# A change to a kernel

A Trainium2 kernel in raw Bass. Each change is traced through the code before it is run; then its result is given, and at the end why.

## The inputs

The reference program's inputs, by name, type and shape:

~~~text
L0_attn_a_x: float32 [4, 1024, 256]
L0_attn_a_norm_w: float32 [256]
L0_attn_a_in_proj_w: float32 [1024, 256]
L0_attn_a_conv_w: float32 [512, 1, 4]
L0_attn_a_conv_b: float32 [512]
L0_attn_a_x_proj_w: float32 [48, 512]
L0_attn_a_dt_proj_w: float32 [512, 16]
L0_attn_a_dt_proj_b: float32 [512]
L0_attn_a_A_log: float32 [512, 16]
L0_attn_a_D_param: float32 [512]
L0_attn_a_out_proj_w: float32 [256, 512]
L0_attn_b_wq: float32 [256, 256]
L0_attn_b_wk: float32 [256, 256]
L0_attn_b_wv: float32 [256, 256]
L0_attn_b_wo: float32 [256, 256]
L0_attn_b_Aq: float32 [256, 8]
L0_attn_b_Bq: float32 [8, 256]
L0_attn_b_Av: float32 [256, 8]
L0_attn_b_Bv: float32 [8, 256]
L0_ffn_fast_b: float32 [16, 16]
L0_ffn_w_fc: float32 [1024, 256]
L0_ffn_w_proj: float32 [256, 1024]
L0_ffn_u: float32 [1024, 16]
L0_ffn_v: float32 [16, 256]
L0_ffn_gate: float32 []
L1_attn_a_W_qkv: float32 [768, 256]
L1_attn_a_b_qkv: float32 [768]
L1_attn_b_ln1_w: float32 [256]
L1_attn_b_ln1_b: float32 [256]
L1_attn_b_q_w: float32 [256, 256]
L1_attn_b_q_b: float32 [256]
L1_attn_b_k_w: float32 [256, 256]
L1_attn_b_k_b: float32 [256]
L1_attn_b_v_w: float32 [256, 256]
L1_attn_b_v_b: float32 [256]
L1_attn_b_o_w: float32 [256, 256]
L1_attn_b_o_b: float32 [256]
L1_attn_b_ln2_w: float32 [256]
L1_attn_b_ln2_b: float32 [256]
L1_attn_b_fc_w: float32 [1024, 256]
L1_attn_b_fc_b: float32 [1024]
L1_attn_b_proj_w: float32 [256, 1024]
L1_attn_b_proj_b: float32 [256]
L1_ffn_gate_w: float32 [256, 8]
L1_ffn_gate_bias: float32 [8]
L1_ffn_w_gate: float32 [8, 256, 128]
L1_ffn_w_up: float32 [8, 256, 128]
L1_ffn_w_down: float32 [8, 128, 256]
L1_ffn_sw_gate: float32 [256, 256]
L1_ffn_sw_up: float32 [256, 256]
L1_ffn_sw_down: float32 [256, 256]
~~~

## The kernel

This version passes the check below. Parts that the changes do not touch are left out, as marked.

~~~python
from contextlib import ExitStack
import numpy as np
import concourse.bass as bass
from concourse import mybir
from concourse.alu_op_type import AluOpType as ALU
F32 = mybir.dt.float32
BF16 = mybir.dt.bfloat16
ACT = mybir.ActivationFunctionType
AX = mybir.AxisListType
P = 128
B, L, D = 4, 1024, 256
T = B * L
TILES = T // P
GT = 4
G = TILES // GT
GN = GT * P
# ... lines 17 to 19 left out
HB = HID // P
class Ctx:
    def __init__(self, nc, ins, stack):
        self.nc, self.ins, self.stack, self.stage = nc, ins, stack, ""
        self.x = self.keep("x", [P, TILES * D])
        self.ident = self.keep("ident", [P, P])
        self.prepared = {}
        self.x_loaded = [nc.alloc_semaphore(f"x_loaded{i}") for i in range(3)]
    def keep(self, name, shape, dt=F32):
        return self.stack.enter_context(self.nc.sbuf_tensor(name, shape, dt))
# ... lines 30 to 33 left out
class Local:
# ... lines 35 to 37 left out
        self.stack = ExitStack().__enter__()
# ... lines 39 to 45 left out
    def sb(self, name, shape, dt=F32):
        return self.stack.enter_context(self.nc.sbuf_tensor(f"{self.stage}_{name}", shape, dt))
    def ps(self, name, shape, dt=F32):
        return self.stack.enter_context(self.nc.psum_tensor(f"{self.stage}_{name}", shape, dt))
    def sem(self, name):
        self.sems.append(self.nc.alloc_semaphore(f"{self.stage}_{name}"))
        return self.sems[-1]
# ... lines 53 to 57 left out
        self.ve = s.sb("var_eps", [P, GT])
        self.rstd = s.sb("rstd", [P, GT])
        self.half = s.sb("minus_half", [P, GT])
# ... lines 61 to 89 left out
    def normalise(self, dve, g, first=False):
        dve.wait_ge(self.rstd_ready, g + 1)
        if not first:
            dve.wait_ge(self.xn_used, g)
        for j in range(GT):
            dve.tensor_scalar(self.xn[:, j, :], self.c.x_tile(self.tile(g, j)), self.mv[:, j, 0:1],
                              self.rstd[:, j:j + 1], ALU.subtract, ALU.mult).then_inc(self.xn_ready, 1)
    def transposes(self, pe, g, first=False):
# ... lines 98 to 131 left out
    def normalise(self, dve, g, z_of, first=False):
        dve.wait_ge(self.rstd_ready, g + 1)
        for j in range(GT):
            dve.tensor_scalar(z_of(j), self.c.x_tile(self.tile(g, j)), self.mv[:, j, 0:1],
                              self.rstd[:, j:j + 1], ALU.subtract, ALU.mult).then_inc(self.z_ready, 1)
        dve.wait_ge(self.r2_ready, g + 1)
        if not first:
            dve.wait_ge(self.xn_used, g)
        for j in range(GT):
            dve.wait_ge(self.z_ready, g * GT + j + 1)
            dve.tensor_scalar(self.xn[:, j, :], z_of(j), self.r2[:, j:j + 1], None, ALU.mult).then_inc(self.xn_ready, 1)
# ... lines 143 to 149 left out
RING = 4
# ... lines 151 to 157 left out
def stage_mamba(c):
    nc = c.nc
    bc = nc.dram_tensor("mamba_bc", (2 * NS, T), F32, kind="Internal").ap()
# ... lines 161 to 192 left out
        def sem(n):
            return S[n]
# ... lines 195 to 211 left out
                    sp.dma_start(dst, src).then_inc(sem("loaded"), 16)
# ... lines 213 to 307 left out
                pe.wait_ge(sem("loaded"), 16 * 7)
# ... lines 309 to 445 left out
                act.wait_ge(sem("loaded"), 16 * 7)
# ... lines 447 to 511 left out
                dve.wait_ge(sem("loaded"), 16 * 7)
# ... lines 513 to 528 left out
def prepare_ffn(c):
# ... lines 530 to 534 left out
    with Local(c, "ffnprep") as s:
# ... lines 536 to 538 left out
        half = s.sb("half", [P, HB + KD])
# ... lines 540 to 551 left out
        loaded, small_loaded = s.sem("loaded"), s.sem("small_loaded")
        step, uf_ready, uf_scaled = s.sem("step"), s.sem("uf_ready"), s.sem("uf_scaled")
        tern_ready, tr_ready, tr_used = s.sem("tern_ready"), s.sem("tr_ready"), s.sem("tr_used")
        diag_ready, scale_filled = s.sem("diag_ready"), s.sem("scale_filled")
        rows = [(wfc[:, b, :], hi[:, b, 0:D], D) for b in range(HB)] + \
# ... lines 557 to 793 left out
AH, AD = 16, 16
PARTS = 6
KS = PARTS * AD
KM = KS + 2
Q_TILES = L // P
HG = 4
QUADS = AH // HG
VP = 32
BLOCKS = 2 * QUADS
# ... lines 803 to 811 left out
def stage_attn(c):
    nc = c.nc
    with Local(c, "attn") as s:
# ... lines 815 to 827 left out
        qT = s.sb("qT", [KM, 2, AH, 512], BF16)
        kT = s.sb("kT", [KM, AH, L], BF16)
        v = s.sb("v", [P, Q_TILES, AH, AD])
        vh = s.sb("vh", [P, 2, HG, Q_TILES, VP])
# ... lines 832 to 838 left out
        rec = s.sb("rec", [P, 2, GT, HG])
# ... lines 840 to 845 left out
        def sem(n):
            return S[n]
# ... lines 848 to 860 left out
        for step in range(-LEAD, KSTEPS + 3):
# ... lines 862 to 873 left out
        RING = items
        with nc.Block() as block:
# ... lines 876 to 879 left out
                    sp.dma_start(w[:, :, i * D:(i + 1) * D], c.ins[n].rearrange("(k p) n -> p k n", p=P)).then_inc(sem("loaded"), 16)
                sp.dma_start(wo[:, :, :], c.ins["attn_wo"].rearrange("(k p) n -> p k n", p=P)).then_inc(sem("loaded"), 16)
                for i, n in enumerate("qv"):
                    sp.dma_start(loraA[:, i, :], c.ins[f"attn_A{n}T"]).then_inc(sem("loaded"), 16)
                    sp.dma_start(loraB[:, i, :], c.ins[f"attn_B{n}"]).then_inc(sem("loaded"), 16)
# ... lines 885 to 892 left out
            def _(pe):
# ... lines 894 to 943 left out
                def values(b, step):
                    n, first, last = block_of(step)
                    half, q = n % 2, n // 2
                    kt, at, size = STEPS[step % PER]
                    pe.wait_ge(sem("exp_ready"), b * (KSTEPS * HG) + step * HG + HG + START["exp_ready"])
                    if first:
                        pe.wait_ge(sem("vh_ready"), b * QUADS + q + 1 + START["vh_ready"])
                        pe.wait_ge(sem("ov_ready"), b * BLOCKS + n + 1)
                    for j in range(HG):
                        mm = pe.matmul(banks[j * VP:(j + 1) * VP, 6 + half, at - half * 512:at - half * 512 + size],
                                       vh[:, q % 2, j, kt, :], probs[step % 2][:, j, 0:size], start=first, stop=last,
                                       skip_group_check=True)
                    mm.then_inc(sem("pv_done"), 1)
# ... lines 957 to 961 left out
                def turn(b, n):
                    at_ring = slot(b, ("turn", n))
                    pe.wait_ge(sem("ov_ready"), b * BLOCKS + n + 1 + START["ov_ready"])
                    for t in range(GT):
                        mm = pe.transpose(banks[:, at_ring, t * P:(t + 1) * P],
                                          ov[:, n % 2 * 512 + t * P:n % 2 * 512 + (t + 1) * P], c.ident[:, :])
                    mm.then_inc(sem("ring_filled"), 1)
                def heads(b):
# ... lines 970 to 983 left out
                pe.sem_inc(sem("pv_done"), START["pv_done"])
                pe.wait_ge(sem("loaded"), 16 * 10)
# ... lines 986 to 994 left out
                    pe.wait_ge(sem("ov_ready"), b * BLOCKS + START["ov_ready"])
# ... lines 996 to 1053 left out
                        pool.wait_ge(sem("pv_done"), b * KSTEPS + (q - 1) * PER + START["pv_done"])
# ... lines 1055 to 1065 left out
            def _(act):
                def evac(b, t, i):
                    act.wait_ge(sem("stT_filled"), (b * Q_TILES + t) * 4 + i + 1)
                    rows = KS if i < 2 else KM
                    heads8 = slice(i % 2 * 8, i % 2 * 8 + 8)
                    if i < 2:
                        dst = qT[0:rows, t // GT, heads8, t % GT * P:(t % GT + 1) * P]
                    else:
                        dst = kT[0:rows, heads8, t * P:(t + 1) * P]
# ... lines 1075 to 1088 left out
                        act.wait_ge(sem("pv_done"), b * KSTEPS + step - 1 + START["pv_done"])
                    act.activation(probs[step % 2][:, j, 0:size], banks[:, SLOTS + (step * HG + j) % SLOTS, 0:size], ACT.Exp, scale=AD ** -0.5)\
                       .then_inc(sem("exp_ready"), 1)
                def copy_sums(b, n):
                    act.wait_ge(sem("pv_done"), b * KSTEPS + starts(n + 1) + START["pv_done"])
                    turned = AT["turn", n - 2] if n >= 2 else AT["turn", n + BLOCKS - 2] - RING
                    act.wait_ge(sem("ring_used"), b * RING + turned + 1 + START["ring_used"])
                    act.copy(ov[:, n % 2 * 512:(n % 2 + 1) * 512], banks[:, 6 + n % 2, :]).then_inc(sem("ov_ready"), 1)
                def heads(b):
                    for step in range(KSTEPS + 2):
                        for j in range(HG):
                            if step < KSTEPS:
                                exps(b, step, j)
                        for n in range(BLOCKS):
                            if step == starts(n + 1) + 1:
                                copy_sums(b, n)
                for n in ("evac_act", "exp_ready", "oT_ready", "ov_ready"):
                    act.sem_inc(sem(n), START[n])
                act.wait_ge(sem("loaded"), 16 * 10)
# ... lines 1108 to 1130 left out
            def _(dve):
                def rotate(b, t):
# ... lines 1133 to 1136 left out
                    qk = banks[:, at, :].rearrange("p (h d) -> p h d", d=AD)
# ... lines 1138 to 1141 left out
                    for e in range(2):
                        last = dve.tensor_tensor(rb2[:, :, :, e], qk2[:, :, :, 1 - e],
# ... lines 1144 to 1171 left out
                def block_max(b, n):
                    half, N0 = n % 2, b * BLOCKS + n
# ... lines 1174 to 1185 left out
                def normalise(b, n):
                    q, half, item = n // 2, n % 2, AT["turn", n]
                    dve.wait_ge(sem("ring_filled"), b * RING + item + 1)
                    oo = banks[:, item % SLOTS, :].rearrange("p (t j d) -> p t j d", j=HG, d=VP)
                    dve.reciprocal(rec[:, half, :, :], oo[:, :, :, AD]).then_inc(sem("rec_ready"), 1)
                    dve.wait_ge(sem("rec_ready"), b * BLOCKS + n + 1)
                    dve.tensor_tensor(o[:, half * GT:half * GT + GT, q * (HG * AD):(q + 1) * (HG * AD)].rearrange("p t (j d) -> p t j d", d=AD),
                                      oo[:, :, :, 0:AD], rec[:, half, :, :].unsqueeze(3).to_broadcast((P, GT, HG, AD)), ALU.mult)\
                       .then_inc(sem("ring_used"), 1)
                def heads(b):
# ... lines 1196 to 1214 left out
                dve.wait_ge(sem("loaded"), 16 * 10)
# ... lines 1216 to 1245 left out
NH, HDIM = 16, 16
SEQ = B
LIN_SCALE = HDIM ** -0.5 * SEQ ** -0.5
def stage_lin(c):
    nc = c.nc
    with Local(c, "lin") as s:
# ... lines 1252 to 1254 left out
        qkv = s.sb("qkv", [P, 2, SEQ, 3, D])
        score = s.sb("score", [P, SEQ, SEQ * NH])
        qk = s.sb("qk", [P, 2, SEQ * D])
# ... lines 1258 to 1260 left out
        loaded, qkv_filled, qkv_copied, biased = s.sem("loaded"), s.sem("qkv_filled"), s.sem("qkv_copied"), s.sem("biased")
# ... lines 1262 to 1264 left out
        def walk(engine, one):
            one(0, 0, False, True, True)
            with engine.Fori(0, (G - 4) // 2) as m:
                one(m * 2 + 1, 1, True, True, True)
                one(m * 2 + 2, 0, True, True, True)
            one(G - 3, 1, True, True, True)
            one(G - 2, 0, True, True, False)
            one(G - 1, 1, True, False, False)
        x4 = c.x[:, :].rearrange("p (q n) -> p q n", q=SEQ)
        with nc.Block() as block:
# ... lines 1275 to 1347 left out
            def _(dve):
                def scores(g, slot, first=False):
# ... lines 1350 to 1361 left out
                def products(g, slot, first=False):
# ... lines 1363 to 1365 left out
                    for q in range(SEQ):
                        for t in range(SEQ):
                            last = dve.tensor_tensor(pv[:, q, t * D:(t + 1) * D].rearrange("p (h d) -> p h d", d=HDIM),
# ... lines 1369 to 1396 left out
SB_ = 2
ROUTED_SCALE = 2.5
TOP_K = 2
SLOT_TILES = T * TOP_K // P + E
ROW = D + 1
# ... lines 1402 to 1410 left out
def prepare_moe(c):
    return {"we": c.keep("moe_we", [P, E, WE]), "ws": c.keep("moe_ws", [P, KD, 2, SB_, P]), "wsd": c.keep("moe_wsd", [P, SB_, D]),
# ... lines 1413 to 1415 left out
            "xd": {n: c.nc.dram_tensor(f"moe_slots_{n}", (SLOT_TILES * P, ROW), F32, kind="Internal").ap() for n in ("moe1", "moe2")},
            "yd": c.nc.dram_tensor("moe_rows", (TOP_K * T, D), F32, kind="Internal").ap(),
            "loaded": c.nc.alloc_semaphore("moe_loaded"), "pad_loaded": c.nc.alloc_semaphore("moe_pad_loaded"),
            "xd_padded": c.nc.alloc_semaphore("moe_xd_padded")}
MOE_LOADS = 4 * KD + 8
def load_moe_weights(c, sp):
# ... lines 1422 to 1433 left out
    sp.dma_start(w["order"][:, :], c.ins["moe_order"].to_broadcast((P, E))).then_inc(w["loaded"], 16)
    sp.dma_start(w["count"][:, :, :], c.ins["moe_count"]).then_inc(w["loaded"], 16)
    sp.dma_start(w["ids"][:, :, :], c.ins["moe_ids"]).then_inc(w["loaded"], 16)
    sp.dma_start(w["starts"][:, :], c.ins["moe_starts"].to_broadcast((P, SLOT_TILES))).then_inc(w["loaded"], 16)
    sp.wait_ge(w["pad_loaded"], 16)
    for n in ("moe1", "moe2"):
        sp.dma_start(w["xd"][n].rearrange("(n p) d -> p n d", p=P),
                     w["pad"][:, :].unsqueeze(1).to_broadcast((P, SLOT_TILES, ROW))).then_inc(w["xd_padded"], 16)
def stage_moe(c, name, out=None):
# ... lines 1443 to 1447 left out
    with Local(c, name) as s:
        st = s.sb("bn_stats", [P, TILES, 6])
        mv = s.sb("moments", [P, TILES, 2])
        ve = s.sb("var_eps", [P, TILES])
        rstd = s.sb("rstd", [P, TILES])
        half = s.sb("minus_half", [P, GT])
        eps = s.sb("eps", [P, GT])
        xr = s.sb("rows", [P, TILES, ROW])
# ... lines 1456 to 1460 left out
        tmp = s.sb("masked", [P, TILES, E])
# ... lines 1462 to 1472 left out
        slot = s.sb("slot", [P, E, TILES])
# ... lines 1474 to 1477 left out
        which = s.sb("which", [1, SLOT_TILES])
# ... lines 1479 to 1501 left out
        first_added, both_added, stored = s.sem("first_added"), s.sem("both_added"), s.sem("stored")
        def xT_at(k, at, n):
            return xT[:, k * T + at:k * T + at + n]
        with ExitStack() as banks:
            def ps(n, shape):
                return banks.enter_context(nc.psum_tensor(f"{name}_{n}", shape, F32))
# ... lines 1508 to 1514 left out
            with nc.Block() as block:
                @block.sync
                def _(sp):
                    def load(i):
                        sp.dma_start(xg[:, i % XRING, :], xd[i * P:(i + 1) * P, :]).then_inc(xg_loaded[i % XRING], 16)
# ... lines 1520 to 1531 left out
                    if out is not None:
                        for g in range(G):
                            b, v = g // 2, g % 2
                            sp.wait_ge(both_added, g * GT + GT)
                            sp.dma_start(out[b, v * GN:(v + 1) * GN, :].rearrange("(n p) d -> p n d", p=P),
                                         c.x[:, g * GT * D:(g + 1) * GT * D].rearrange("p (n d) -> p n d", d=D)).then_inc(stored, 16)
                        sp.wait_ge(stored, 16 * G)
                @block.gpsimd
                def _(pool):
                    pool.memset(half[:, :], -0.5).then_inc(half_ready, 1)
                    pool.memset(eps[:, :], EPS).then_inc(half_ready, 1)
                    pool.wait_ge(half_ready, 2)
                    for g in range(G):
                        at = slice(g * GT, (g + 1) * GT)
                        pool.wait_ge(moments_ready, g * GT + GT)
                        pool.tensor_tensor(ve[:, at], mv[:, at, 1], eps[:, :], ALU.add).then_inc(eps_added, 1)
                        pool.wait_ge(eps_added, g + 1)
                        pool.tensor_tensor(rstd[:, at], ve[:, at], half[:, :], ALU.pow).then_inc(rstd_ready, 1)
# ... lines 1550 to 1570 left out
                def _(pe):
# ... lines 1572 to 1587 left out
                    def up(n):
                        g, b, to = n // SB_, n % SB_, units[n % 2]
# ... lines 1590 to 1641 left out
                    def h_T(rnd, r):
                        pe.wait_ge(h2_ready, rnd * XRING + r + 1)
                        pe.transpose(htp[r % 2], h2[:, r % 2, :], c.ident[:, :]).then_inc(hT_filled, 1)
# ... lines 1645 to 1656 left out
                    def round_(rnd, first=False, last=False):
                        up_at, down_at = weights_at(rnd)
                        for r in range(XRING):
                            if r < XRING - 1:
                                rows_T(rnd, r + 1)
                            elif not last:
                                rows_T(rnd + 1, 0)
                            gate_up(rnd, r, up_at[r])
                            if not (first and r < 1):
                                h_T(rnd if r >= 1 else rnd - 1, (r - 1) % XRING)
                            if not (first and r < Y_LAG):
                                rows_down(rnd if r >= Y_LAG else rnd - 1, (r - Y_LAG) % XRING, down_at[r], first)
# ... lines 1669 to 1678 left out
                def _(act):
                    def copy_out(g):
                        act.wait_ge(tr_ready, g + 1)
                        for k in range(KD):
                            act.copy(xT_at(k, g * GN, GN), trp[:, k, :]).then_inc(xT_ready, 1)
# ... lines 1684 to 1694 left out
                    def rows_T(rnd, r):
                        act.wait_ge(xgT_filled, rnd * XRING + r + 1)
                        act.copy(xgT[:, r % 2, :], xgp[r % 2]).then_inc(xgT_ready, 1)
# ... lines 1698 to 1700 left out
                    def round_(rnd, last=False):
                        for r in range(XRING):
                            if r < XRING - 1:
                                rows_T(rnd, r + 1)
                            elif not last:
                                rows_T(rnd + 1, 0)
                            rows_silu(rnd, r)
# ... lines 1708 to 1712 left out
                def _(dve):
# ... lines 1714 to 1725 left out
                    def normalise(g):
                        dve.wait_ge(rstd_ready, g + 1)
                        for t in range(g * GT, (g + 1) * GT):
                            dve.tensor_scalar(xr[:, t, 0:D], c.x_tile(t), mv[:, t, 0:1], rstd[:, t:t + 1], ALU.subtract,
                                              ALU.mult).then_inc(xn_ready, 1)
# ... lines 1731 to 1788 left out
                    def table():
# ... lines 1790 to 1796 left out
                        for to, src in ((tab[:, 0:ROUNDS, 0, :], by_round), (tab[:, 0:ROUNDS, 1, Y_LAG:], by_round[:, :, 0:XRING - Y_LAG]),
                                        (tab[:, 1:ROUNDS + 1, 1, 0:Y_LAG], by_round[:, :, XRING - Y_LAG:])):
                            dve.tensor_scalar(to, src, -1.0, float(WE), ALU.add, ALU.mult).then_inc(tab_ready, 1)
# ... lines 1800 to 1841 left out
                    def round_(rnd, first=False, second=False):
                        for r in range(XRING):
                            rows_h(rnd, r)
                            if not (first and r < 1):
                                rows_hT(rnd if r >= 1 else rnd - 1, (r - 1) % XRING)
                            if not (first and r < Y_LAG):
                                rows_y(rnd if r >= Y_LAG else rnd - 1, (r - Y_LAG) % XRING, first or (second and r < Y_LAG))
# ... lines 1849 to 1863 left out
                            dve.wait_ge(first_added, t + 1)
                            dve.scalar_tensor_tensor(c.x_tile(t), xr[:, t, 0:D], w[:, 1, t:t + 1], c.x_tile(t), ALU.mult,
                                                     ALU.add).then_inc(both_added, 1)
MH, MD = 16, 16
# ... lines 1868 to 1876 stand in the diff
        w0 = s.sb("w0", [P, KD, 3 * D])
        w = s.sb("w", [P, KD, 3 * D])
        b0 = s.sb("b0", [P, 3 * D])
        bias = s.sb("bias", [P, 3 * D])
        ln = s.sb("ln", [P, KD, 4])
        qkv = s.sb("qkv", [P, GT, 3 * D])
        low = s.sb("low", [P, GT, 2 * D])
        expo = s.sb("expo", [P, GT, 2 * D])
        qp = s.ps("qp", [P, 2, 1024])
        loaded, w_ready, biasp_ready, bias_ready = s.sem("loaded"), s.sem("w_ready"), s.sem("biasp_ready"), s.sem("bias_ready")
        qkv_filled, qkv_biased, low_ready, exp_ready, qkv_ready = (s.sem("qkv_filled"), s.sem("qkv_biased"), s.sem("low_ready"),
                                                                   s.sem("exp_ready"), s.sem("qkv_ready"))
        with nc.Block() as block:
            @block.sync
            def _(sp):
                sp.dma_start(w0[:, :, :], c.ins["mix_wT"].rearrange("(k p) n -> p k n", p=P)).then_inc(loaded, 16)
                sp.dma_start(b0[:, :], c.ins["mix_b"].to_broadcast((P, 3 * D))).then_inc(loaded, 16)
# ... lines 1894 to 1903 stand in the diff
                    pe.wait_ge(norm.xT_ready, g * KD + KD)
                    for j in range(GT):
                        if not (first and j < 2):
                            pe.wait_ge(qkv_biased, g * GT + j - 1)
# ... lines 1908 to 1913 left out
                for n, size in ((0, 512), (512, 256)):
                    for k in range(KD):
                        mm = pe.matmul(qp[:, 0, n:n + size], ln[:, k, 1:2].to_broadcast((P, P)), w0[:, k, n:n + size],
# ... lines 1917 to 1922 left out
                with pe.Fori(1, G) as g:
                    norm.transposes(pe, g)
                    project(g)
            @block.gpsimd
            def _(pool):
# ... lines 1928 to 1935 stand in the diff
            def _(act):
                def exps(g, first=False):
                    for j in range(GT):
                        act.wait_ge(low_ready, g * GT + j + 1)
                        if not first:
                            act.wait_ge(qkv_ready, g * GT - GT + j + 1)
                        act.activation(expo[:, j, :], low[:, j, :], ACT.Exp).then_inc(exp_ready, 1)
                norm.copy_out(act, 0)
                exps(0, first=True)
                with act.Fori(1, G) as g:
                    norm.copy_out(act, g, qkv_filled, g * GT)
# ... lines 1947 to 1967 stand in the diff
                dve.wait_ge(loaded, 48)
                for k in range(KD):
                    dve.tensor_scalar(w[:, k, :], w0[:, k, :], ln[:, k, 0:1], None, ALU.mult).then_inc(w_ready, 1)
                norm.normalise(dve, 0, z_tiles(0), first=True)
# ... lines 1972 to 1975 left out
                norm.normalise(dve, 1, z_tiles(1))
                take(0, first=True)
                elu(0)
                with dve.Fori(1, G - 1) as g:
                    norm.moments(dve, g + 1)
                    norm.normalise(dve, g + 1, z_tiles(g + 1))
# ... lines 1982 to 1985 left out
def load_finish_weights(c, sp, fw):
    for dst, src in ((fw["wo"][:, :, :], c.ins["mix_oT"].rearrange("(k p) n -> p k n", p=P)),
                     (fw["ob"][:, :], c.ins["mix_ob"].to_broadcast((P, D))),
                     (fw["ln"][:, :, :], c.ins["mix_ln"].rearrange("(k p) n -> p k n", p=P)),
                     (fw["fc"][:, :, :], c.ins["mix_fcT"].rearrange("(k p) n -> p k n", p=P)),
                     (fw["fcb0"][:, :], c.ins["mix_fcb"]),
# ... lines 1992 to 2155 stand in the diff
        norm = Norm(c, s)
        za, xT, trp = s.sb("za", [P, GT, D]), norm.xT, norm.trp
        ot = s.sb("ot", [P, GT, D])
        oT = s.sb("oT", [P, KD, GN])
        wo, ob, ln, fc, fcb0, wp, pb, loaded = (fw[n] for n in ("wo", "ob", "ln", "fc", "fcb0", "wp", "pb", "loaded"))
        fcb = s.sb("fcb", [P, HB])
        h = s.sb("h", [P, HB, GN])
        hp = s.ps("hp", [P, 4, GN])
        yp = s.ps("yp", [P, GT, D])
# ... lines 2165 to 2171 left out
        with nc.Block() as block:
            @block.sync
            def _(sp):
                def load(g, first=False):
                    if not first:
                        sp.wait_ge(ot_used, g)
                    sp.dma_start(ot[:, :, :], scr_o[bass.ds(g * GN, GN), :].rearrange("(j p) d -> p j d", p=P)).then_inc(o_loaded, 16)
# ... lines 2179 to 2188 left out
            def _(pe):
                def turn(g, first=False):
                    pe.wait_ge(o_loaded, g * 16 + 16)
                    if not first:
                        pe.wait_ge(norm.xT_ready, g * KD)
                    for k in range(KD):
                        for j in range(GT):
                            mm = pe.transpose(trp[:, k, j * P:(j + 1) * P], ot[:, j, k * P:(k + 1) * P], c.ident[:, :])
                    mm.then_inc(ot_used, 1)
# ... lines 2198 to 2252 left out
            def _(act):
                def turned(g, first=False):
                    act.wait_ge(ot_used, g + 1)
                    if not first:
                        act.wait_ge(a_ready, g)
                    for k in range(KD):
                        act.copy(oT[:, k, :], trp[:, k, :]).then_inc(oT_ready, 1)
# ... lines 2260 to 2278 left out
            def _(dve):
                def attend(g, first=False):
# ... lines 2281 to 2283 left out
                    for i in range(2):
                        dve.tensor_tensor(flat(za[:, 2 * i:2 * i + 2, :]), flat(yp[:, 2 * i:2 * i + 2, :]),
                                          z[:, bass.ds(g * GT * D + i * 2 * D, 2 * D)], ALU.add).then_inc(za_step, 1)
# ... lines 2287 to 2304 left out
                def add(g):
# ... lines 2306 to 2308 left out
                    dve.tensor_tensor(xg3, xg3, pb[:, :].unsqueeze(1).to_broadcast((P, GT, D)), ALU.add).then_inc(xb_ready, 1)
# ... lines 2310 to 2320 left out
                add(0)
                with dve.Fori(1, G - 1) as g:
                    attend(g + 1)
                    add(g)
# ... lines 2325 to 2342 stand in the diff
        @block.sync
        def _(sp):
            def load(q, at, n):
                sp.dma_start(c.x[:, (q * 8 + at) * D:(q * 8 + at + n) * D].rearrange("p (n d) -> p n d", d=D),
                             x_in[q, at * P:(at + n) * P, :].rearrange("(n p) d -> p n d", p=P))\
                  .then_inc(c.x_loaded[0 if (q, at) == (0, 0) else 1], 16)
            load(0, 0, GT)
            sp.dma_start(c.ident[:, :], ident_in).then_inc(c.x_loaded[2], 16)
            load(0, GT, GT)
            for q in range(1, B):
                load(q, 0, 2 * GT)
def build(nc, ins, out):
    with ExitStack() as stack:
        c = Ctx(nc, ins, stack)
# ... lines 2357 to 2384 left out
def host_layouts(a):
    def t(w):
        return np.ascontiguousarray(np.swapaxes(np.asarray(w), -1, -2))
# ... lines 2388 to 2398 left out
    chan = np.concatenate([m["conv_w"].reshape(-1, 4), m["conv_b"][:, None], m["dt_proj_b"][:, None], m["D_param"][:, None]], axis=1)
    out["mb_chan"] = chan.reshape(4, P, 7).transpose(1, 0, 2)
    out["mb_alog"] = m["A_log"].reshape(4, P, 16).transpose(1, 0, 2)
# ... lines 2402 to 2404 left out
    for n in ("wq", "wk", "wv", "wo", "Bq", "Bv"):
        out["attn_" + n] = np.asarray(a["L0_attn_b_" + n])
    out["attn_AqT"], out["attn_AvT"] = t(a["L0_attn_b_Aq"]), t(a["L0_attn_b_Av"])
    out["lin_wT"] = t(np.asarray(a["L1_attn_a_W_qkv"]).reshape(16, 3, 16, D).transpose(1, 0, 2, 3).reshape(3 * D, D))
    out["lin_b"] = np.asarray(a["L1_attn_a_b_qkv"]).reshape(16, 3, 16).transpose(1, 0, 2).reshape(1, 3 * D)
    out["gate_w"] = np.asarray(a["L1_ffn_gate_w"])
    out["gate_bias"] = np.asarray(a["L1_ffn_gate_bias"]).reshape(1, -1)
    for n in ("w_gate", "w_up", "w_down", "sw_gate", "sw_up", "sw_down"):
# ... lines 2413 to 2420 stand in the diff
    out["mix_fcT"] = t(m["fc_w"])
    out["mix_fcb"] = t(m["fc_b"].reshape(HB, P))
    out["mix_pT"] = t(m["proj_w"])
    out["mix_pb"] = m["proj_b"].reshape(1, D)
    return out
def kernel(**inputs):
# ... lines 2427 to 2430 left out
    for name, a in {**host_layouts(inputs), **host_constants()}.items():
        a = np.ascontiguousarray(a)
# ... lines 2433 to 2438 left out
~~~

## The check

Each version is built for the chip and then run in the instruction-level simulator with its race detector on. The run must end, and the outputs must be finite and agree with the reference within bounds. A version can fail by a data race, a semaphore race, a deadlock, NaN or inf, wrong values, a read of memory that it has not written, or a refusal by the build. The simulator fills memory that was never written with NaN and refuses most reads of bytes that still belong to an earlier tile.

## Change 1, to the kernel above

~~~diff
--- before.py
+++ after.py
@@ -1868,9 +1868,12 @@
 SET = P // MH
 SETS = GN // SET
 QUAD = 4
-STACK = P // MD
 HALF = SETS // 2
-def mix_project(c, z, scr, stored, qz, cleared):
+HEADW = 3 * MD
+STRIP = 32
+QUADS_M = 4
+PER_ROUND = QUAD * QUADS_M
+def mix_project(c, z, scr, stored, rows, cleared):
     nc = c.nc
     with Local(c, "mixA") as s:
         norm = TwiceNorm(c, s)
@@ -1894,10 +1897,8 @@
                 sp.dma_start(ln[:, :, :], c.ins["mix_ln"].rearrange("(k p) n -> p k n", p=P)).then_inc(loaded, 16)
                 with sp.Fori(0, G) as g:
                     sp.wait_ge(qkv_ready, g * GT + GT)
-                    for i in range(3):
-                        sp.dma_start(scr[i, bass.ds(g * GN, GN), :].rearrange("(j p) d -> p j d", p=P),
-                                     qkv[:, :, i * D:(i + 1) * D]).then_inc(stored, 16)
-                sp.wait_ge(stored, 48 * G)
+                    sp.dma_start(scr[bass.ds(g * GN, GN), :].rearrange("(j p) d -> p j d", p=P), qkv[:, :, :]).then_inc(stored, 16)
+                sp.wait_ge(stored, 16 * G)
             @block.tensor
             def _(pe):
                 def project(g, first=False):
@@ -1928,8 +1929,11 @@
                 norm.pool_prologue(pool)
                 norm.power(pool, 0)
                 norm.power(pool, 1)
-                for slot in range(2):
-                    pool.memset(qz[:, slot, :, :, :].rearrange("p a i n -> p (a i n)"), 0.0).then_inc(cleared, 1)
+                qk, v = rows
+                pool.memset(qk[:, :, :].rearrange("p i n -> p (i n)"), 0.0).then_inc(cleared, 1)
+                pool.memset(v[:, :, :, :].rearrange("p i a n -> p (i a n)"), 0.0).then_inc(cleared, 1)
+                pool.wait_ge(cleared, 2)
+                pool.memset(v[:, :, :, MD:MD + 1].rearrange("p i a n -> p (i a n)"), 1.0).then_inc(cleared, 1)
                 with pool.Fori(2, G) as g:
                     norm.power(pool, g)
             @block.scalar
@@ -1947,21 +1951,23 @@
                     exps(g)
             @block.vector
             def _(dve):
+                def heads(t, j, width):
+                    return t[:, j, :].rearrange("p (h n) -> p h n", n=width)
                 def take(g, first=False):
                     if not first:
-                        dve.wait_ge(stored, g * 48)
+                        dve.wait_ge(stored, g * 16)
                         dve.wait_ge(exp_ready, g * GT)
                     for j in range(GT):
                         dve.wait_ge(qkv_filled, g * GT + j + 1)
                         dve.tensor_tensor(qkv[:, j, :], qp[:, j % 2, 0:3 * D], bias[:, :], ALU.add).then_inc(qkv_biased, 1)
                     for j in range(GT):
                         dve.wait_ge(qkv_biased, g * GT + j + 1)
-                        dve.tensor_scalar(low[:, j, :], qkv[:, j, 0:2 * D], 0.0, None, ALU.min).then_inc(low_ready, 1)
+                        dve.tensor_scalar(heads(low, j, 2 * MD), heads(qkv, j, HEADW)[:, :, 0:2 * MD], 0.0, None, ALU.min).then_inc(low_ready, 1)
                 def elu(g):
                     for j in range(GT):
                         dve.wait_ge(exp_ready, g * GT + j + 1)
-                        dve.scalar_tensor_tensor(qkv[:, j, 0:2 * D], qkv[:, j, 0:2 * D], 0.0, expo[:, j, :], ALU.max,
-                                                 ALU.add).then_inc(qkv_ready, 1)
+                        qk = heads(qkv, j, HEADW)[:, :, 0:2 * MD]
+                        dve.scalar_tensor_tensor(qk, qk, 0.0, heads(expo, j, 2 * MD), ALU.max, ALU.add).then_inc(qkv_ready, 1)
                 def z_tiles(g):
                     return lambda j: z[:, bass.ds((g * GT + j) * D, D)]
                 norm.moments(dve, 0)
@@ -1992,164 +1998,172 @@
                      (fw["wp"][:, :, :], c.ins["mix_pT"].rearrange("(b p) n -> p b n", p=P)),
                      (fw["pb"][:, :], c.ins["mix_pb"].to_broadcast((P, D)))):
         sp.dma_start(dst, src).then_inc(fw["loaded"], 16)
-def mix_heads(c, scr, scr_o, stored_o, qz, cleared, fw):
+def mix_heads(c, scr, scr_o, stored_o, rows, cleared, fw):
     nc = c.nc
+    qk, v = rows
     with Local(c, "mixB") as s:
         NHALF = T // SET // HALF
-        kh = s.sb("kh", [P, 2, HALF, MD])
-        vh = s.sb("vh", [P, 2, HALF, MD])
-        ve = s.sb("v_one", [P, 2, HALF, MD + 1])
+        ROUNDS_M = 2 * NHALF
         mask = s.sb("mask", [P, P])
-        kT = s.sb("kT", [P, 2, HALF // STACK, P])
-        qT = s.sb("qT", [P, 2, QUAD, P])
-        sm = s.sb("sm", [P, 2, QUAD, P])
-        rec = s.sb("rec", [P, 2, HALF])
+        kT = s.sb("kT", [P, 2, QUADS_M, P])
+        qT = s.sb("qT", [P, 2, QUADS_M, P])
+        sm = s.sb("sm", [P, 2, QUAD, QUADS_M, P])
+        ovT = s.sb("ovT", [P, 2, QUADS_M, P])
+        rec = s.sb("rec", [P, 2, PER_ROUND])
         oh = s.sb("oh", [P, 2, HALF, MD])
-        ktp = s.ps("ktp", [P, HALF // STACK, P])
-        qtp = s.ps("qtp", [P, 2, QUAD, P])
-        sp_ = s.ps("sp", [P, 2, QUAD, P])
-        op = s.ps("op", [P, 2, 512])
-        OB = 16
-        QH = HALF // QUAD
+        ktp = s.ps("ktp", [P, QUADS_M, P])
+        qtp = s.ps("qtp", [P, QUADS_M, P])
+        sp_ = s.ps("sp", [P, QUAD, QUADS_M, P])
+        ovp = s.ps("ovp", [P, QUADS_M, P])
+        op = s.ps("op", [P, PER_ROUND, STRIP])
         mask_loaded = s.sem("mask_loaded")
         loaded = [s.sem("loaded_even"), s.sem("loaded_odd")]
-        v_ready, kt_filled, kt_ready = s.sem("v_ready"), s.sem("kt_filled"), s.sem("kt_ready")
-        qt_filled, qt_ready, s_filled, s_ready = s.sem("qt_filled"), s.sem("qt_ready"), s.sem("s_filled"), s.sem("s_ready")
-        pv_done, rec_ready, o_ready = s.sem("pv_done"), s.sem("rec_ready"), s.sem("o_ready")
-        LOAD = 16 * (HALF // STACK + 2)
-        def in_dram(which, n):
-            return which[bass.ds(n * HALF * SET, HALF * SET), :].rearrange("(a t) (h d) -> (t h) a d", t=SET, d=MD)
+        kt_filled, kt_ready, qt_filled, qt_ready = s.sem("kt_filled"), s.sem("kt_ready"), s.sem("qt_filled"), s.sem("qt_ready")
+        s_filled, s_ready, ov_filled, ov_ready = s.sem("s_filled"), s.sem("s_ready"), s.sem("ov_filled"), s.sem("ov_ready")
+        o_filled, rec_ready, o_ready = s.sem("o_filled"), s.sem("rec_ready"), s.sem("o_ready")
+        def sets_of(i):
+            i = i % 4
+            return i // 2, (i % 2) * PER_ROUND
+        def walk(engine, one):
+            for i in range(4):
+                one(0, i, first=True)
+            with engine.Fori(1, NHALF // 2 - 1) as m:
+                for i in range(4):
+                    one(m, i)
+            for i in range(4):
+                one(NHALF // 2 - 1, i, last=True)
         with nc.Block() as block:
             @block.sync
             def _(sp):
                 def load(n, slot, first=False):
                     if not first:
-                        sp.wait_ge(qt_filled, (n - 1) * QH)
-                        sp.wait_ge(v_ready, n - 1)
-                    for a in range(HALF // STACK):
-                        src = scr[0, bass.ds(n * HALF * SET + a * STACK * SET, STACK * SET), :]
-                        src = src.rearrange("(a t) (h d) -> (t h) a d", t=SET, d=MD)
-                        dst = qz[:, slot, a, :, :].rearrange("p i n -> p (i n)")[:, 0:STACK * P]
-                        sp.dma_start(diagonal(dst), src).then_inc(loaded[slot], 16)
-                    sp.dma_start(kh[:, slot, :, :], in_dram(scr[1], n)).then_inc(loaded[slot], 16)
-                    sp.dma_start(vh[:, slot, :, :], in_dram(scr[2], n)).then_inc(loaded[slot], 16)
-                def diagonal(block_):
-                    step = P + MD
-                    whole = block_
-                    ap = whole[:, 0:(STACK - 1) * step + MD]
-                    return bass.AP(tensor=ap.tensor, offset=ap.offset, ap=[list(ap.ap[0]), [step, STACK], [1, MD]])
+                        sp.wait_ge(ov_filled, n * 2 - 2)
+                    src = scr[bass.ds(n * HALF * SET, HALF * SET), :].rearrange("(a t) (h e) -> (t h) a e", t=SET, e=HEADW)
+                    sp.dma_start(qk[:, slot, 0:HALF * STRIP].rearrange("p (a e) -> p a e", e=STRIP), src[:, :, 0:2 * MD]).then_inc(loaded[slot], 16)
+                    sp.dma_start(v[:, slot, :, 0:MD], src[:, :, 2 * MD:HEADW]).then_inc(loaded[slot], 16)
                 def store(n, slot):
                     sp.wait_ge(o_ready, n * 2 + 2)
-                    sp.dma_start(in_dram(scr_o, n), oh[:, slot, :, :]).then_inc(stored_o, 16)
+                    dst = scr_o[bass.ds(n * HALF * SET, HALF * SET), :].rearrange("(a t) (h d) -> (t h) a d", t=SET, d=MD)
+                    sp.dma_start(dst, oh[:, slot, :, :]).then_inc(stored_o, 16)
                 sp.dma_start(mask[:, :], c.ins["token_mask"]).then_inc(mask_loaded, 16)
-                sp.wait_ge(cleared, 2)
+                sp.wait_ge(cleared, 3)
                 load(0, 0, first=True)
                 load(1, 1, first=True)
                 load_finish_weights(c, sp, fw)
                 with sp.Fori(0, NHALF // 2 - 1) as m:
                     for slot in range(2):
+                        load(m * 2 + slot + 2, slot)
                         store(m * 2 + slot, slot)
-                        load(m * 2 + slot + 2, slot)
                 store(NHALF - 2, 0)
                 store(NHALF - 1, 1)
                 sp.wait_ge(stored_o, 16 * NHALF)
             @block.tensor
             def _(pe):
-                def queries(n, slot, i, first=False):
-                    if not (first and i < 2):
-                        pe.wait_ge(qt_ready, n * QH + i - 1)
-                    for m in range(QUAD):
-                        at = QUAD * i + m
-                        mm = pe.transpose(qtp[:, i % 2, m, :], qz[:, slot, at // STACK, at % STACK, :], c.ident[:, :])
-                    mm.then_inc(qt_filled, 1)
-                def half(n, slot, first=False):
-                    pe.wait_ge(loaded[slot], (n - slot) * (LOAD // 2) + LOAD)
-                    if not first:
-                        pe.wait_ge(kt_ready, n)
-                    for a in range(HALF // STACK):
-                        mm = pe.transpose(ktp[:, a, :], kh[:, slot, a * STACK:(a + 1) * STACK, :].rearrange("p a d -> p (a d)"),
-                                          c.ident[:, :])
-                    mm.then_inc(kt_filled, 1)
-                    queries(n, slot, 0, first)
-                    queries(n, slot, 1, first)
-                    for i in range(QH + 1):
-                        if i < QH:
-                            if i == 0:
-                                pe.wait_ge(kt_ready, n + 1)
-                            pe.wait_ge(qt_ready, n * QH + i + 1)
-                            if not (first and i < 2):
-                                pe.wait_ge(s_ready, n * QH + i - 1)
-                            pe.matmul(sp_[:, i % 2, :, :].rearrange("p m n -> p (m n)"), kT[:, slot, i * QUAD // STACK, :],
-                                      qT[:, i % 2, :, :].rearrange("p m n -> p (m n)"), start=True,
-                                      stop=True).then_inc(s_filled, 1)
-                            if i + 2 < QH:
-                                queries(n, slot, i + 2)
-                        if i > 0:
-                            q = i - 1
-                            pe.wait_ge(s_ready, n * QH + q + 1)
-                            if q == 0:
-                                pe.wait_ge(v_ready, n + 1)
-                            if q % (QH // 2) == 0 and not first:
-                                pe.wait_ge(o_ready, n * 2 - 1 + q // (QH // 2))
-                            for m in range(QUAD):
-                                at = QUAD * q + m
-                                mm = pe.matmul(op[:, at // OB, (at % OB) * (MD + 1):(at % OB + 1) * (MD + 1)],
-                                               sm[:, q % 2, m, :], ve[:, slot, at, :], start=True, stop=True)
-                            mm.then_inc(pv_done, 1)
-                half(0, 0, first=True)
-                half(1, 1)
-                with pe.Fori(1, NHALF // 2) as m:
-                    half(m * 2, 0)
-                    half(m * 2 + 1, 1)
+                def turn(m, i, first=False):
+                    slot, at = sets_of(i)
+                    r = m * 4 + i
+                    pe.wait_ge(loaded[slot], (m + i // 4) * 32 + 32)
+                    for to, col, filled, ready in ((ktp, MD, kt_filled, kt_ready), (qtp, 0, qt_filled, qt_ready)):
+                        if not (first and i == 0):
+                            pe.wait_ge(ready, r)
+                        for q in range(QUADS_M):
+                            mm = pe.transpose(to[:, q, :], qk[:, slot, (at + QUAD * q) * STRIP + col:(at + QUAD * q) * STRIP + col + P], c.ident[:, :])
+                        mm.then_inc(filled, 1)
+                def scores(m, i, first=False):
+                    r = m * 4 + i
+                    pe.wait_ge(kt_ready, r + 1)
+                    pe.wait_ge(qt_ready, r + 1)
+                    if not (first and i == 0):
+                        pe.wait_ge(s_ready, r * QUAD)
+                    for q in range(QUADS_M):
+                        for j in range(QUAD):
+                            mm = pe.matmul(sp_[:, j, q, :], kT[j * STRIP:j * STRIP + MD, i % 2, q, :],
+                                           qT[j * STRIP:j * STRIP + MD, i % 2, q, :], start=True, stop=True)
+                    mm.then_inc(s_filled, 1)
+                def values(m, i, first=False):
+                    slot, at = sets_of(i)
+                    r = m * 4 + i
+                    pe.wait_ge(s_ready, (r + 1) * QUAD)
+                    if not (first and i == 0):
+                        pe.wait_ge(ov_ready, r)
+                    for q in range(QUADS_M):
+                        for j in range(QUAD):
+                            mm = pe.matmul(ovp[j * STRIP:(j + 1) * STRIP, q, :], v[:, slot, at + QUAD * q + j, :],
+                                           sm[:, i % 2, j, q, :], start=True, stop=True)
+                    mm.then_inc(ov_filled, 1)
+                def turn_back(m, i, first=False):
+                    r = m * 4 + i
+                    pe.wait_ge(ov_ready, r + 1)
+                    if not (first and i == 0):
+                        pe.wait_ge(o_ready, r)
+                    for q in range(QUADS_M):
+                        mm = pe.transpose(op[:, QUAD * q:QUAD * (q + 1), :].rearrange("p a n -> p (a n)"), ovT[:, i % 2, q, :], c.ident[:, :])
+                    mm.then_inc(o_filled, 1)
+                def round_(m, i, first=False, last=False):
+                    scores(m, i, first)
+                    before = not (first and i == 0)
+                    if before:
+                        values(m, i - 1, first)
+                    if not (last and i == 3):
+                        turn(m, i + 1)
+                    if before:
+                        turn_back(m, i - 1, first)
+                turn(0, 0, first=True)
+                walk(pe, round_)
+                values(NHALF // 2 - 1, 3)
+                turn_back(NHALF // 2 - 1, 3)
             @block.scalar
             def _(act):
-                def half(n, slot, first=False):
-                    act.wait_ge(kt_filled, n + 1)
-                    act.copy(kT[:, slot, :, :].rearrange("p a n -> p (a n)"),
-                             ktp[:, :, :].rearrange("p a n -> p (a n)")).then_inc(kt_ready, 1)
-                    for i in range(QH):
-                        act.wait_ge(qt_filled, n * QH + i + 1)
+                def turned(m, i, first=False):
+                    r = m * 4 + i
+                    for to, frm, filled, ready in ((kT, ktp, kt_filled, kt_ready), (qT, qtp, qt_filled, qt_ready)):
+                        act.wait_ge(filled, r + 1)
                         if not (first and i < 2):
-                            act.wait_ge(s_filled, n * QH + i - 1)
-                        act.copy(qT[:, i % 2, :, :].rearrange("p m n -> p (m n)"),
-                                 qtp[:, i % 2, :, :].rearrange("p m n -> p (m n)")).then_inc(qt_ready, 1)
-                half(0, 0, first=True)
-                half(1, 1)
-                with act.Fori(1, NHALF // 2) as m:
-                    half(m * 2, 0)
-                    half(m * 2 + 1, 1)
+                            act.wait_ge(s_filled, r - 1)
+                        act.copy(to[:, i % 2, :, :].rearrange("p q n -> p (q n)"),
+                                 frm[:, :, :].rearrange("p q n -> p (q n)")).then_inc(ready, 1)
+                def values(m, i, first=False):
+                    r = m * 4 + i
+                    act.wait_ge(ov_filled, r + 1)
+                    if not (first and i < 2):
+                        act.wait_ge(o_filled, r - 1)
+                    act.copy(ovT[:, i % 2, :, :].rearrange("p q n -> p (q n)"),
+                             ovp[:, :, :].rearrange("p q n -> p (q n)")).then_inc(ov_ready, 1)
+                def round_(m, i, first=False, last=False):
+                    if not (first and i == 0):
+                        values(m, i - 1, first)
+                    if not (last and i == 3):
+                        turned(m, i + 1, first)
+                turned(0, 0, first=True)
+                walk(act, round_)
+                values(NHALF // 2 - 1, 3)
             @block.vector
             def _(dve):
-                def normalise(n, slot, i, early):
-                    dve.wait_ge(pv_done, n * QH + (i + 1) * (QH // 2))
-                    if i == 0 and not early:
-                        dve.wait_ge(stored_o, (n - 1) * 16)
-                    o = op[:, i, 0:OB * (MD + 1)].rearrange("p (a d) -> p a d", d=MD + 1)
-                    dve.reciprocal(rec[:, slot, i * OB:(i + 1) * OB], o[:, :, MD]).then_inc(rec_ready, 1)
-                    dve.wait_ge(rec_ready, n * 2 + i + 1)
-                    dve.tensor_tensor(oh[:, slot, i * OB:(i + 1) * OB, :], o[:, :, 0:MD],
-                                      rec[:, slot, i * OB:(i + 1) * OB].unsqueeze(2).to_broadcast((P, OB, MD)),
-                                      ALU.mult).then_inc(o_ready, 1)
-                def half(n, slot, first=False, early=False):
-                    dve.wait_ge(loaded[slot], (n - slot) * (LOAD // 2) + LOAD)
-                    dve.tensor_copy(ve[:, slot, :, 0:MD], vh[:, slot, :, :]).then_inc(v_ready, 1)
-                    for i in range(QH):
-                        dve.wait_ge(s_filled, n * QH + i + 1)
-                        if i >= 2 and i - 2 == QH // 2 - 1:
-                            normalise(n, slot, 0, early)
-                        if not (first and i < 2):
-                            dve.wait_ge(pv_done, n * QH + i - 1)
-                        dve.tensor_tensor(sm[:, i % 2, :, :], sp_[:, i % 2, :, :],
-                                          mask[:, :].unsqueeze(1).to_broadcast((P, QUAD, P)), ALU.mult).then_inc(s_ready, 1)
-                    normalise(n, slot, 1, early)
-                for slot in range(2):
-                    last = dve.memset(ve[:, slot, :, MD:MD + 1], 1.0)
+                def masked(m, i, first=False):
+                    r = m * 4 + i
+                    dve.wait_ge(s_filled, r + 1)
+                    if not (first and i < 2):
+                        dve.wait_ge(ov_filled, r - 1)
+                    for j in range(QUAD):
+                        dve.tensor_tensor(sm[:, i % 2, j, :, :], sp_[:, j, :, :],
+                                          mask[:, :].unsqueeze(1).to_broadcast((P, QUADS_M, P)), ALU.mult).then_inc(s_ready, 1)
+                def normalise(m, i, first=False):
+                    slot, at = sets_of(i)
+                    r = m * 4 + i
+                    dve.wait_ge(o_filled, r + 1)
+                    if i % 2 == 0 and not first:
+                        dve.wait_ge(stored_o, (m * 2 + i // 2 - 1) * 16)
+                    dve.reciprocal(rec[:, i % 2, :], op[:, :, MD]).then_inc(rec_ready, 1)
+                    dve.wait_ge(rec_ready, r + 1)
+                    dve.tensor_tensor(oh[:, slot, at:at + PER_ROUND, :], op[:, :, 0:MD],
+                                      rec[:, i % 2, :].unsqueeze(2).to_broadcast((P, PER_ROUND, MD)), ALU.mult).then_inc(o_ready, 1)
+                def round_(m, i, first=False, last=False):
+                    masked(m, i, first)
+                    if not (first and i == 0):
+                        normalise(m, i - 1, first)
                 dve.wait_ge(mask_loaded, 16)
-                half(0, 0, first=True, early=True)
-                half(1, 1, early=True)
-                with dve.Fori(1, NHALF // 2) as m:
-                    half(m * 2, 0)
-                    half(m * 2 + 1, 1)
+                walk(dve, round_)
+                normalise(NHALF // 2 - 1, 3)
 def mix_finish(c, z, scr_o, fw):
     nc = c.nc
     with Local(c, "mixC") as s:
@@ -2325,18 +2339,18 @@
                 add(G - 1)
 def stage_mix(c):
     nc = c.nc
-    scr = nc.dram_tensor("mix_qkv", (3, T, D), F32, kind="Internal").ap()
+    scr = nc.dram_tensor("mix_qkv", (T, 3 * D), F32, kind="Internal").ap()
     scr_o = nc.dram_tensor("mix_out", (T, D), F32, kind="Internal").ap()
     with Local(c, "mix") as s:
         z = s.sb("z", [P, TILES * D])
         stored, stored_o = s.sem("stored"), s.sem("stored_o")
-        qz, cleared = s.sb("qz", [P, 2, HALF // STACK, STACK, P]), s.sem("cleared")
-        mix_project(c, z, scr, stored, qz, cleared)
+        rows, cleared = (s.sb("qk", [P, 2, HALF * STRIP + MD]), s.sb("v", [P, 2, HALF, STRIP])), s.sem("cleared")
+        mix_project(c, z, scr, stored, rows, cleared)
         with Local(c, "mixW") as s2:
             fw = {"wo": s2.sb("wo", [P, KD, D]), "ob": s2.sb("ob", [P, D]), "ln": s2.sb("ln", [P, KD, 4]),
                   "fc": s2.sb("fc", [P, KD, HID]), "fcb0": s2.sb("fcb0", [P, HB]), "wp": s2.sb("wp", [P, HB, D]),
                   "pb": s2.sb("pb", [P, D]), "loaded": s2.sem("loaded")}
-            mix_heads(c, scr, scr_o, stored_o, qz, cleared, fw)
+            mix_heads(c, scr, scr_o, stored_o, rows, cleared, fw)
             mix_finish(c, z, scr_o, fw)
 def load_x(c, x_in, ident_in):
     with c.nc.Block() as block:
@@ -2413,8 +2427,8 @@
         out[n] = np.asarray(a["L1_ffn_" + n])
     m = {n: np.asarray(a["L1_attn_b_" + n]) for n in
          ("ln1_w", "ln1_b", "q_w", "q_b", "k_w", "k_b", "v_w", "v_b", "o_w", "o_b", "ln2_w", "ln2_b", "fc_w", "fc_b", "proj_w", "proj_b")}
-    out["mix_wT"] = t(np.concatenate([m["q_w"], m["k_w"], m["v_w"]], axis=0))
-    out["mix_b"] = np.concatenate([m["q_b"], m["k_b"], m["v_b"]]).reshape(1, 3 * D)
+    out["mix_wT"] = t(np.stack([m[n].reshape(MH, MD, D) for n in ("q_w", "k_w", "v_w")], axis=1).reshape(3 * D, D))
+    out["mix_b"] = np.stack([m[n].reshape(MH, MD) for n in ("q_b", "k_b", "v_b")], axis=1).reshape(1, 3 * D)
     out["mix_ln"] = np.stack([m["ln1_w"], m["ln1_b"], m["ln2_w"], m["ln2_b"]], axis=1)
     out["mix_oT"] = t(m["o_w"])
     out["mix_ob"] = m["o_b"].reshape(1, D)
~~~

### Trace

1. The diff, in order.
   - Constants: `STACK` goes; HEADW=48, STRIP=32, QUADS_M=4 and PER_ROUND=16 arrive. With SET=8, SETS=64 and HALF=32, NHALF = 4096/8/32 = 16.
   - mix_project SP: one DMA per g into `scr` (T, 768); `stored` counts 16 per g.
   - mix_project Pool: memsets of `qk` and `v`, then a ones column; `cleared` reaches 3.
   - mix_project DVE: `low` and `qkv` are viewed per head.
   - mix_heads: every engine is rewritten over 32 rounds. PSUM tensors are ktp, qtp, sp_, ovp, op.
   - stage_mix: shapes of `scr`, `qk`, `v`. Host: column order of `mix_wT` and `mix_b`.

2. Host order against the device. `np.stack(..., axis=1)` gives (16,3,16,D), flattened to 768: each head holds q16, k16, v16. The bias is stacked the same way. `heads(qkv, j, HEADW)[:, :, 0:2 * MD]` is therefore [P,16,32], all q and k; `low` and `expo` at width 32 are [P,16,32] over 512 columns. Max-plus-exp covers the same values as before, and v is untouched. The shapes agree.

3. `stored`. take(1) waits 16, so the DMA for g=0 has read qkv. The DMA for g=1 needs `qkv_ready` 8, which follows take(1), so only one is in flight. take(7) waits 112; the end waits 128. This closes on `dve.wait_ge(stored, g * 16)`.

4. Pool memsets. The ones column overwrites zeros, and `pool.wait_ge(cleared, 2)` orders the two writes. SP loads only after `sp.wait_ge(cleared, 3)`, and writes only `v[:, slot, :, 0:MD]`, so column 16 stays 1 and columns 17..31 stay 0. The rearrange of the `MD:MD + 1` slice folds (i a n) with strides 1024, 32 and a size-1 n: one run of 64 at step 32. A builder that ignores size-1 dims accepts that. The printed lines do not show the folding code, so a small doubt remains.

5. Space. `qz` was 2*4*8*128*4 = 32768 B; `qk` is 2*1040*4 = 8320 B and `v` 8192 B. In mixB, `sm` grows by 12288 B and `ovT` adds 4096 B, while kh, vh and ve (12544 B) go. The total falls. PSUM: ktp 2 KiB, qtp 2, sp_ 8, ovp 2, op 2: exactly 16 KiB, eight banks. mixA's `qp` is in a Local that has closed, and the enclosing mix and mixW Locals as printed hold no PSUM.

6. Loads. `"(a t) (h e) -> (t h) a e"`: t steps 768, h steps 48, and 16*48 = 768, so (t h) is one step of 48. src[:, :, 0:32] fits `qk` as [128,32,32], and 32:48 fits `v` as [128,32,16].

7. Is any unwritten byte read by the offset transposes? The last k window is at=16, q=3: 28*32+16 = 912 to 1040, the full row width. Columns 1024..1039 are never loaded but are zeroed by the memset. After transposing, partitions 32j..32j+15 hold set j's k (col=16) or q (col=0). The other 16 hold neighbours that scores does not read.

8. Scores legality and banks. K=16 operands start at 0/32/64/96 on both sides. Do row tiles collide? The Trainium skill's PSUM page says different row tiles must not access one bank at the same time. `sp_[:, j, q, :]` puts row tile j in bank j alone, since [QUADS_M, P] fp32 is 2048 B. The increment is on the last matmul; the tensor engine page states that MATMULs complete in program order, so it covers all sixteen.

9. Values. out `ovp[j*32:(j+1)*32, q, :]` is v.T @ sm, M=32, N=128, in one bank with four column tiles in distinct quadrants, each with all 128 rows. Does one `start=True` spoil another group? The PSUM page confines clearing to bank × quadrants and to bits, and no group accumulates, so data survives. All 128 partitions are written before the copy. turn_back gives op[token, set, 32], with column 16 the sum; `op[:, :, MD]` is the denominator. The orientation [k, q] of `sp_` is that of the old product, with the mask applied in the same layout.

10. Buffer waits by number, r = 4m+i.
   - ktp/qtp: turn(1) waits ready 1, so the copy of round 0 is done.
   - kT/qT[r%2]: turned(2) waits s_filled 1, which is scores(0).
   - sp_: scores(1) waits s_ready 4.
   - sm: masked(2) waits ov_filled 1.
   - ovp: values(1) waits ov_ready 1.
   - ovT: ACT values(2) waits o_filled 1.
   - op: turn_back(1) waits o_ready 1.

   `rec` is protected too: o_filled r+1 follows turn_back(r), which waited for o_ready r.

11. Does the index -1 break at m≥1? values(1,-1): r=3, `sets_of` takes -1%4 = 3, giving slot 1, at 16; -1%2 = 1, matching round 3. `first` is False there, so every wait is taken. turn(m,4): slot 0, loaded wait (m+1)*32+32, the next half in that slot. For last, m=7, i=3 skips turn(32), and the tail calls finish round 31. The indices hold.

12. Slot reuse. load(2) waits ov_filled 2: rounds 0 and 1 have read `v`, and their `qk` transposes precede those matmuls. load(15) waits 28: rounds up to 27, half 13, slot 1. Each loaded[slot] wait counts both DMAs of a half, and the next pair on that semaphore is issued only after PE has passed that half's turns.

13. Deadlock with load before store? load(2) needs values(1), in PE round 2, with turns only up to half 1; it passes. store(0) needs normalise(1), in DVE round 2. turn(4) in PE round 3 needs load(2), already issued. load(3) needs ov_filled 4, values(3) in round 4, whose scores(4) need only load(2). normalise(4) waits stored_o 16, store(0), issued before load(3). Steady trips repeat this: store(2m) precedes load(2m+3), and normalise(4m+6) needs store(2m+1), which precedes load(2m+4). No cycle.

14. stored_o. Normalise of half n waits (n-1)*16, meant for stores 0..n-2. Can store(n-1) also be in flight? It needs o_ready 2n, which can be reached before that wait, and SP does not wait for store(n-2) in between. The DMA page warns that two DMAs sharing one semaphore can meet a count early. The removed lines had the identical value and overlap, `dve.wait_ge(stored_o, (n - 1) * 16)`, with store(n-1) equally free, so the change adds no new exposure. On the chip it remains a weakness, and a modest risk of C is left. SP also has load(n+1) waiting on ov_filled 2n between the two stores, which spaces them.

15. Weighing. No certain fault stands. Remaining doubts are the shared stored_o count, the size-1 fold in the memset, and builder rules for 16-row operands at partition 96. The riskiest new access is the row-tiled write into `sp_`, closed by `sp_[:, j, q, :]` giving each row tile its own bank, and by `pe.wait_ge(s_ready, r * QUAD)` for reuse. The forecast is a pass.

Verdict before the run: it passes the check (chance of passing: 82 in 100).

### Result

The version failed with a semaphore race.

~~~text
SemaphoreRace: DVE (I-22894) waits for semaphore $107 mix_stored_o >= 224, which can be met by SP (I-21932) (incremented it to 224) and also by SP (I-21936) (incremented it to 240): on hardware the wait may pass after either.
~~~

## Trying a fix

Step 14 found this overlap. For half 15, DVE's 224 counts stores 0 to 13; SP's first increment is store(13), while 240 is store(14), free after `o_ready` 30. Making each store await its predecessor's full count orders every uncounted increment after the counted ones.

~~~diff
--- before.py
+++ after.py
@@ -2043,4 +2043,5 @@
                     sp.dma_start(v[:, slot, :, 0:MD], src[:, :, 2 * MD:HEADW]).then_inc(loaded[slot], 16)
                 def store(n, slot):
+                    sp.wait_ge(stored_o, n * 16)
                     sp.wait_ge(o_ready, n * 2 + 2)
                     dst = scr_o[bass.ds(n * HALF * SET, HALF * SET), :].rearrange("(a t) (h d) -> (t h) a d", t=SET, d=MD)
~~~

Store n now starts only after stores 0 to n-1 have landed, so the increment to 240 follows the one to 224, and every loop trip gets the same order. Store 0 waits for zero. No deadlock arises: the new wait depends only on DMAs already issued, and the final 256 is unchanged. No memory or semaphore is added. A fault hidden by the first message remains the main risk. Chance of passing: 87 in 100.

The patched version passed the check.

The run confirms that the new SP wait removes the race and brings no other failure; it was not run on a chip. The patch cures the fault: each store's increments now follow all earlier ones. It gives up two stores in flight at once, and SP issues nothing while it waits. A separate count per slot, as `loaded` has, would keep that overlap.

## Why change 1 failed

An increment that a wait does not count is safe when it is ordered after the wait or after the counted increments, or when the counted increments are already ordered before the wait. Before the change, DVE's own wait on `loaded[slot]` was for a load issued after the last counted store; that the checker took this as putting the counted increments before the wait is inferred. On a chip, the Trainium skill's DMA page warns, early completions can fill a shared count, so `oh` could be overwritten while the earlier store still reads it.

The trace in hindsight. Step 14 held the fault and let it go. It said "The removed lines had the identical value and overlap" and that "the change adds no new exposure". It compared the value and the freedom of store(n-1), but not the order that had put store(n-2) before the wait.

In the passing kernel SP ran `store(m * 2 + slot, slot)` before `load(m * 2 + slot + 2, slot)`, and DVE began each half with `dve.wait_ge(loaded[slot], (n - slot) * (LOAD // 2) + LOAD)`. So for every n from 2 to 15, DVE had seen a load issued after store(n-2). The change swapped the two SP lines and dropped that DVE wait. Up to n=14 the normalise still follows `turn(m, i + 1)`, which waits for load(n+1); `if not (last and i == 3)` skips that turn for half 15.

The step also said that load(n+1) "spaces them". The end of the SP code shows load(15), store(13), then `store(NHALF - 2, 0)` with no load between. A load between two stores is in any case no wait for the first. Step 13 ran the new order for deadlock only, and step 14 treated the DMA page's warning as a modest risk inherited from the old code. Step 15 then wrongly concluded "No certain fault stands" and forecast a pass. The patched version makes SP wait for the earlier store itself, so it does not depend on where the loads stand.

To carry over. When a change swaps loads and stores on a DMA queue or drops a load wait, recheck every wait on a semaphore that two DMAs in flight share, the peeled last trip included. An unchanged wait value does not show unchanged protection.
